# A change to a kernel

A Trainium2 kernel in raw Bass. Each change is traced through the code before it is run; then its result is given, and at the end why.

## The inputs

From the reference program:

~~~python
kernel_name = 'mk_adaln_ffn_d2_seqx_r4_6b55d6'
~~~

The reference program's inputs, by name, type and shape:

~~~text
x: float32 [16, 256, 512]
cond_2048: float32 [16, 512]
L0_cond_rms_weight: float32 [512]
L0_cond_Wk: float32 [512, 512]
L0_cond_Wo: float32 [512, 512]
L0_cond_ln_gamma: float32 [512]
L0_cond_ln_beta: float32 [512]
L0_ffn_w1: float32 [2048, 512]
L0_ffn_w2: float32 [2048, 512]
L0_ffn_w3: float32 [512, 2048]
L1_ffn_Wr: float32 [512, 8]
L1_ffn_We: float32 [8, 512, 512]
L1_ffn_be: float32 [8, 512]
~~~

## The kernel

This version passes the check below. Parts that the changes do not touch are left out, as marked.

~~~python
from contextlib import ExitStack
import concourse.bass as bass
from concourse import mybir
F32 = mybir.dt.float32
F32R = mybir.dt.float32r
BF16 = mybir.dt.bfloat16
I16 = mybir.dt.int16
I32 = mybir.dt.int32
U32 = mybir.dt.uint32
ALU = mybir.AluOpType
ACT = mybir.ActivationFunctionType
AX = mybir.AxisListType
P = 128
QD = 32
NQ = P // QD
# ... lines 16 to 18 left out
def adaln_ffn_moe(nc, x, cond, taps, rms_w, WkT, WoT, gamma, beta, w1T, w2T, w3T, Wr, We, be, out):
    B, S, D = x.shape
    FF = w1T.shape[1]
    E = We.shape[0]
    K = taps.shape[1]
    TOK = B * S
    NT = TOK // P
    TB = S // P
    BLK = 8
    NBLK = B * BLK
    KD = D // P
# ... lines 30 to 32 left out
    NI = D // NQ
    OB = 16
    CB = S // OB
    NCB = B * CB
    HB2 = NCB // 2
    NJ = D // 64
    BH = B // 2
    GI = 4
    NG = 64 // GI
    PADW = 3 * OB
    KEEP = 12
    RING = 8
    WCOUNT = float(D * FF)
    NK = 2 * NT
    MT = NK - 2 + E - 1
    UN = 4
# ... lines 49 to 55 stand in the diff
    CC = NK // 4
    assert K == OB and QD == 2 * OB and NCB == 2 * P and NT % RING == 0 and GI % 4 == 0
    assert S // BLK == QD and TB == 2 and KD == NQ and NBLK == P and K <= QD and D == CH
    assert NJ * OB == P and K * E == P and CB == OB and BH * CB == P
    ctx = ExitStack()
    with ctx:
        def sem(name):
            return ctx.enter_context(nc.semaphore(name))
        def dram(name, shape):
            return nc.dram_tensor(name, shape, F32, kind="Internal").ap()
        proj_d = dram("proj_scratch", (B, D))
        taps_d = dram("taps_scratch", (D, PADW))
        x1_d = out.rearrange("b s d -> (b s) d")
        z_d = nc.dram_tensor("z_scratch", (TOK + 1, ZW), I32, kind="Internal").ap()
# ... lines 70 to 72 left out
        def place(name, at, shape, dt=F32):
            n = 4 if dt in (F32, F32R) else 2
            size = n
            for s in shape[1:]:
                size *= s
            assert at >= 0 and at + size // 4 <= words, (name, at, size, words)
            return nc.alloc_sbuf_tensor_at(name, list(shape), dt, offset=base + 4 * at)
# ... lines 80 to 82 left out
        NI = D // NJ
        XW = place("XW", a_x, [P, 2, NI, CB + 1, BH])
        assert a_x + (NI + IL) * (CB + 1) * BH <= a_w12
# ... lines 86 to 88 left out
        a_bd = a_x + 2 * (CB + 1) * BH * NI
        BD = place("BD", a_bd, [P, NI, NJ, 2, OB])
        IA, IB, IC = (a_w3 - a_bd) // (2 * P), (a_T - a_bd) // (2 * P), (a_T + RING * D - a_bd) // (2 * P)
        assert (IA, IB, IC) == (28, 44, 60)
        a = a_bd + NI * 2 * P
        ST = [place(f"ST{i}", a - 4 * 2 * P + i * D, [P, CB // 2, NI]) for i in range(2)]
        GS = place("GS", a, [P, CB, BH, OB])
        V = place("V", a + BH * S, [P, KD, K, E])
        a_v = a + BH * S
# ... lines 98 to 108 left out
        assert OB * ZP <= (CB + 1) * BH * NI
        a_s = a_h + 4 * FF
        assert a + 2 * FF <= a_s
        Y = [place(f"Y{i}", a_s + D * i, [P, D]) for i in range(3)]
        QT = [QT0, place("QT1", a_s + D * 3, [P, KF, P], BF16)]
        PJ = [place(f"PJ{i}", a_s + D * (5 + i), [P, D]) for i in range(2)]
        X1 = [place(f"X1{i}", a_s + D * 8 + D // 2 * 5 + 2 * D + D * i, [P, D]) for i in range(2)]
        X1T = place("X1T", a_s + D * 7, [P, KD, P])
        JUNK = place("JUNK", a_s + D * 8, [P, D], BF16)
        WkS = place("WkS", a_s, [P, KD, D])
        WoS = place("WoS", a_s + KD * D, [P, KD, D])
        a = a_s + 8 * D
        Iy = [place(f"Iy{i}", a + D // 2 * (1 + i), [P, D], I16) for i in range(2)]
        Qy = [place(f"Qy{i}", a + D // 2 * (1 + i), [P, D], BF16) for i in range(2)]
        QyT = [place(f"QyT{i}", a + D // 2 * (3 + i), [P, KD, P], BF16) for i in range(2)]
        a += D // 2 * 5
        GAM = place("GAM", a, [P, D])
        BET = place("BET", a + D, [P, D])
        STL = place("STL", a - 4 * (D // 2), [P, BH - 2, CB, NI - IL])
        STB = place("STB", a_s + 5 * D, [P, CB, NI])
        TMP = place("TMP", a + 2 * D, [P, FF], I16)
        TMPB = place("TMPB", a + 2 * D, [P, FF], BF16)
        a += 2 * D + FF // 2
        TZ = place("TZ", a, [P, KD, PADW])
        WRT = place("WRT", a + KD * PADW, [P, KD, E])
        SELK = place("SELK", a + KD * PADW + KD * E, [P, E])
        STEP = place("STEP", a + KD * PADW + KD * E + E, [1, E])
        LG0 = place("LG0", a + KD * PADW + KD * E + 2 * E, [P, P])
        assert KD * E + 2 * E + P <= KD * PADW
        a += KD * 2 * PADW
        IDF = place("IDF", a, [P, P])
        IDB = place("IDB", a + P, [P, P], BF16)
        sm = place("sm", a + P + P // 2, [P, 112])
        R = place("R", a_w3, [P, D])
        RT = place("RT", a_w3 + D, [P, KD, P])
        RW = place("RW", a_w3 + 2 * D, [P, D])
# ... lines 145 to 149 left out
        JUNKW = place("JUNKW", a_s + D * 3, [P, FF], BF16)
# ... lines 151 to 154 left out
        MSK = place("MSK", a_w3 + 7 * D + 3 * P, [P, B])
        AMX = place("AMX", a_w3 + 7 * D + 3 * P + B, [P, B])
        DOT, KSS, KRS, SCO, ATC = (sm[:, 64 + i:65 + i] for i in range(5))
        GMX, GSM = sm[0:1, 70:70 + B], EROW[:, 2 * P:2 * P + B]
# ... lines 159 to 173 left out
        NH = 2
        WPART = place("WPART", a_w3 + 7 * D + 3 * P + 2 * B + KD * B, [P, 12])
        NEXP = KD * D
# ... lines 177 to 184 left out
        BEB = place("BEB", 2 * (where[1] + 1) * NEXP, [P, E, D])
# ... lines 186 to 188 left out
        AOH = [place(f"AOH{i}", a_v - BH * S + CC * P // 2 * i, [P, P, CC], BF16) for i in range(2)]
# ... lines 190 to 220 left out
        assert a + MW + MT * UN + 16 <= a_s + 8 * D
        LG, L2, OH1, OH2, CAND, IOE = (place(n, a_s + 8 * D + NR * i, [P, NT, E]) for i, n in
                                       enumerate(("LG", "L2", "OH1", "OH2", "CAND", "IOE")))
        SA = LG
        GE = place("GE", a_s + 8 * D + 4 * NR, [1, MT, E])
        assert MT * E <= 2 * NR + 2 * NT
        a = a_s + 8 * D
# ... lines 228 to 234 left out
        assert a + 56 + UN * E <= a_s + 8 * D + 2 * NR
        a = a_s + 8 * D + 6 * NR
# ... lines 237 to 241 left out
        CUM = place("CUM", a_s + 8 * D + NR, [P, E, NT], BF16)
# ... lines 243 to 261 left out
        assert a <= a_s + 8 * D + 5 * (D // 2) + 2 * D + FF // 2
# ... lines 263 to 276 left out
        st_in, xw_copied, xw_v = [sem(f"st_in{i}") for i in range(2)], sem("xw_copied"), sem("xw_v")
        z_out, z_free = sem("z_out"), sem("z_free")
# ... lines 279 to 293 left out
        g_done, u_done, silu_done, hm_done = (sem(n) for n in ("g_done", "u_done", "silu_done", "hm_done"))
# ... lines 295 to 297 left out
        hint_done, qh_done, down_done, x1_done = (sem(n) for n in ("hint_done", "qh_done", "down_done", "x1_done"))
        bd_zero, bd_zero_v = sem("bd_zero"), sem("bd_zero_v")
        bd_in = [sem(f"bd_in{i}") for i in range(3)]
        conv_done, z_done = sem("conv_done"), sem("z_done")
        route_v, route_e = sem("route_v"), sem("route_e")
# ... lines 303 to 307 left out
        wh_done, w_low, be_in = sem("wh_done"), sem("w_low"), sem("be_in")
# ... lines 309 to 317 left out
        PIECES = [(0, 4), (4, 12), (12, IA), (IA, IB), (IB, IC), (IC, NI)]
        LATE_XW = 2 * (B - 2)
        def group(r):
            return r % NG
        def z_rows(h):
            return bass.AP(z_d.tensor, h * BH * S * ZW, [[OB * ZW, P], [ZW, OB], [1, ZW]])
        def piece_of(g):
            return next(i for i, (first, end) in enumerate(PIECES) if first <= GI * g < end)
# ... lines 326 to 349 left out
        def over(t, first, n):
            return t[:, first:first + n].rearrange("p (o n) -> p o n", o=1).broadcast_to([P, CC, n])
# ... lines 352 to 357 left out
        def _(sp):
# ... lines 359 to 366 left out
            sp.dma_start(RW[:], bass.AP(rms_w.tensor, 0, [[0, P], [1, D]])).then_inc(att_in, 16)
            sp.dma_start(QB[:], bass.AP(cond.tensor, D, [[0, P], [1, D]])).then_inc(att_in, 16)
# ... lines 369 to 371 left out
            sp.dma_start(GAM[:], bass.AP(gamma.tensor, 0, [[0, P], [1, D]])).then_inc(norm_in, 16)
            sp.dma_start(BET[:], bass.AP(beta.tensor, 0, [[0, P], [1, D]])).then_inc(norm_in, 16)
# ... lines 374 to 383 left out
            sp.dma_start(bass.AP(z_d.tensor, TOK * ZW, [[8, D // 8], [1, 8]]), TZ[0:D // 8, 0, 0:8].bitcast(I32)).then_inc(ext_in, 16)
            sp.dma_start(bass.AP(z_d.tensor, TOK * ZW + D, [[2, 1], [1, 2]]), TZ[0:1, 0, 0:2].bitcast(I32)).then_inc(ext_in, 16)
# ... lines 386 to 388 left out
            sp.dma_start(proj_d, PROJ[0:B, :]).then_inc(proj_out, 16)
# ... lines 390 to 392 left out
            def load_pj(b):
                if b >= 3:
                    sp.wait_ge(sum_done, TB * (b - 2))
                sp.dma_start(PJ[b % 2][:], bass.AP(proj_d.tensor, b * D, [[0, P], [1, D]])).then_inc(pj_in[b % 2], 16)
            def store_x1(n):
                sp.wait_ge(x1_done, n + 1)
                sp.dma_start(x1_d[n * P:n * P + P, :], X1[n % 2][:]).then_inc(x1_out[n % 2], 16)
            def load_xr(n):
                if n < KEEP + RING:
                    sp.wait_ge(w_tern, 12)
                else:
                    sp.wait_ge(x1_done, n - RING + 1)
                sp.dma_start(XR[:, n % RING, :], x.rearrange("b s d -> (b s) d")[n * P:n * P + P, :]).then_inc(x_in[n % RING], 16)
            def stage_xw(i):
                b, c = i // 2, i % 2
                for t in range(TB):
                    sp.wait_ge(x1_out[t], 16 * b + 16)
                if i >= 2:
                    sp.wait_ge(xw_copied, i - 1)
                sp.dma_start(ST[c][:], bass.AP(x1_d.tensor, b * S * D + c * (CB // 2) * OB * D,
                                               [[NI, P], [OB * D, CB // 2], [1, NI]])).then_inc(st_in[c], 16)
            def stage_late():
                for t in range(TB):
                    sp.wait_ge(x1_out[t], 16 * (B - 2))
                sp.dma_start(STL[:].rearrange("p b k i -> p (b k) i"),
                             bass.AP(x1_d.tensor, BH * S * D + IL, [[NI, P], [OB * D, (BH - 2) * CB], [1, NI - IL]])).then_inc(st_in[0], 16)
            def stage_last(b):
# ... lines 420 to 426 stand in the diff
                for j in range(NJ):
                    sp.dma_start(BD[j:P:NJ, first:end, j, :, :].rearrange("p i a o -> p i (a o)"),
                                 bass.AP(taps_d.tensor, (j * NI + first) * PADW, [[1, OB], [PADW, end - first], [1, 2 * OB]])) \
                        .then_inc(bd_in[i % 3], 16)
            def store_g(n):
                b, tt = n // TB, n % TB
                if n == 0:
                    sp.wait_ge(ext_in, 48)
                sp.wait_ge(g_read, n + 1)
                sp.dma_start(bass.AP(g_d.tensor, K - 1 + b * (S + OB) + tt * P,
                                        [[E * PITCH - 1, K], [PITCH, E], [1, P]]), GT[n % 2][:]).then_inc(g_out[n % 2], 16)
            def load_gs(b):
                for t in range(TB):
                    sp.wait_ge(g_out[t], 16 * b + 16)
                if b == BH:
                    sp.wait_ge(route_e, 1)
                sp.dma_start(GS[:, :, b % BH, :],
                             bass.AP(g_d.tensor, b * (S + OB), [[PITCH, P], [OB, CB], [1, OB]])).then_inc(gs_in, 16)
            def turn_y(n):
                sp.wait_ge(yqt_done, n + 1)
                if n >= 2:
                    sp.wait_ge(u_done, NH * (n - 1))
                sp.dma_start_transpose(QyT[n % 2][:], Qy[n % 2][:]).then_inc(qyt_in[n % 2], 16)
            def turn_h(n, h):
                k = KF // 2
                sp.wait_ge(qh_done, NH * n + h + 1)
                if n >= 2:
                    sp.wait_ge(down_done, n - 1)
                sp.dma_start_transpose(QT[n % 2][:, k * h:k * h + k, :], Qh[:, P * k * h:P * k * h + P * k]) \
                    .then_inc(qt_in[h][n % 2], 16)
            load_pj(1)
            load_pj(2)
            for c in range(1, 4):
                load_w3(c)
            sp.dma_start(bass.AP(g_d.tensor, 0, [[PITCH, P], [S + OB, B], [1, OB]]),
# ... lines 462 to 475 stand in the diff
                    store_x1(s - 3)
# ... lines 477 to 482 stand in the diff
                    load_xr(s + 5)
                if 4 <= s < NT:
                    stage_xw(s - 4)
                if tile(s - 4) and s - 4 < NT - 1:
                    store_g(s - 4)
# ... lines 488 to 498 stand in the diff
            sp.wait_ge(bd_zero_v, 3)
            sp.wait_ge(bd_in[0], 16 * NJ)
            load_bd(3)
            load_gs(B - 1)
            stage_last(B - 1)
            sp.wait_ge(bd_zero, 6)
            sp.wait_ge(bd_zero_v, 4)
            sp.wait_ge(bd_in[1], 16 * NJ)
            load_bd(4)
# ... lines 508 to 519 stand in the diff
            sp.wait_ge(conv_done, NG + 7)
            load_expert(0)
# ... lines 522 to 528 stand in the diff
            halves = [sp.value_load(FLAG[0:1, m:m + 1], min_val=16, max_val=32) for m in range(LATE)]
            for half in halves:
                sp.wait_ge(z_out, half)
                sp.sem_inc(z_free, 1)
            sp.wait_ge(conv_done, NG + 15)
            load_expert(3)
# ... lines 535 to 542 stand in the diff
            sp.wait_ge(acc_in, 16)
            def rows_of(m, i, _):
                if m == 1:
                    sp.wait_ge(first_done, 2)
                if 0 < m < UN:
                    sp.wait_ge(landed, sp.value_load(BEF4[0:1, m:m + 1], min_val=1, max_val=m + 1))
                if m >= UN:
                    counts = [sp.value_load(BEF[0:1, m, j:j + 1], min_val=16, max_val=scattered(0, MT)) for j in range(UN)]
                    for j, count in enumerate(counts):
                        sp.wait_ge(y_out[j], count)
                sp.sem_inc(rows_free, 1)
            over_slots(rows_of)
            for i in range(UN):
                sp.wait_ge(y_out[i], scattered(i, MT))
            sp.wait_ge(acc_done, 2 * E)
            sp.dma_start(bass.AP(out.tensor, ND * D, [[OB * D, CB], [S * D, BH], [1, D]]), ACC[:]).then_inc(out_done, 16)
            sp.wait_ge(out_done, 16)
        @block.gpsimd
        def _(pool):
# ... lines 562 to 572 left out
            pool.affine_select(out=MSK[:], in_=ONES[:, 0:B], compare_op=ALU.is_ge, fill=0.0, base=0,
                               pattern=[[-BLK, B]], channel_multiplier=1).then_inc(const, 1)
# ... lines 575 to 577 left out
            pool.affine_select(out=MSK[:], in_=MSK[:], compare_op=ALU.is_ge, fill=0.0, base=BLK - 1,
                               pattern=[[BLK, B]], channel_multiplier=-1)
# ... lines 580 to 620 left out
            def y_units(n):
                t = n % 2
                pool.wait_ge(w_step, 8)
                if n >= 2:
                    pool.wait_ge(silu_done, NH * (n - 1))
# ... lines 626 to 629 left out
            def h_scales(n):
                t = n % 2
                pool.wait_ge(hsq_done, NH * (n + 1))
# ... lines 633 to 636 left out
                pool.wait_ge(hmc_done, NH * (n + 1))
# ... lines 638 to 649 left out
            def taps_by_router():
                pool.wait_ge(w_tern, 12)
                pool.wait_ge(taps_in, 32)
                for k in range(KD):
                    i = pool.tensor_tensor(V[:, k], TZ[:, k, OB:2 * OB].rearrange("p (u o) -> p u o", o=1).broadcast_to([P, K, E]),
                                           WRT[:, k, :].rearrange("p (o e) -> p o e", o=1).broadcast_to([P, K, E]), ALU.mult)
                i.then_inc(v_done, 1)
            def stage(s):
                if s <= 0:
                    return
                if s == NT:
                    pool.wait_ge(u_done, NH * NT)
                if tile(s - 1):
                    h_scales(s - 1)
# ... lines 664 to 669 stand in the diff
                    pool.memset(BD[:, IC:NI], 0.0).then_inc(bd_zero, 1)
                if tile(s + 3):
                    rstd(s + 3)
                if tile(s + 2):
                    y_scales(s + 2)
                    y_units(s + 2)
                if tile(s + 4):
                    token_sum(s + 4)
                if s == 2:
                    taps_by_router()
                if s == 4:
                    pool.memset(XW[:, 0, :, 0, :], 0.0).then_inc(bd_zero, 1)
                if s == 18:
                    pool.wait_ge(x1_done, KEEP)
                    pool.memset(XW[:, 1, 0:IL, 0, :], 0.0).then_inc(bd_zero, 1)
# ... lines 685 to 698 left out
            pool.wait_ge(down_done, NT)
            pool.memset(BD[:, IA + 8:IB], 0.0).then_inc(bd_zero, 1)
            pool.wait_ge(x1_done, NT)
            pool.memset(BD[:, IB + 8:IC], 0.0).then_inc(bd_zero, 1)
            for t in range(TB):
                pool.wait_ge(x1_out[t], 16 * B)
            pool.wait_ge(x1t_done, NT)
            pool.iota(IOE[:].bitcast(I32), pattern=[[0, NT], [1, E]], base=0, channel_multiplier=0).then_inc(route_p, 1)
            pool.iota(IOS[:], pattern=[[1, P]], base=0, channel_multiplier=0).then_inc(route_p, 1)
            pool.iota(PIDI[:], pattern=[[0, 1]], base=0, channel_multiplier=1).then_inc(route_p, 1)
            pool.memset(ONB[:], 1.0).then_inc(route_p, 1)
            pool.memset(TRI[:], -1.0).then_inc(route_p, 1)
            pool.wait_ge(route_p, 5)
            pool.affine_select(out=TRI[:], in_=TRI[:], compare_op=ALU.is_ge, fill=0.0, base=0,
                               pattern=[[-1, P]], channel_multiplier=1).then_inc(route_p, 1)
            pool.memset(STEP[:], -1.0).then_inc(route_p, 1)
            pool.wait_ge(route_p, 7)
            pool.memset(STEP[:, 0:1], 4.0)
            pool.memset(STEP[:, 1:2], -3.0)
            pool.memset(STEP[:, 2:3], 1.0)
            pool.memset(STEP[:, 3:4], -3.0)
# ... lines 720 to 725 stand in the diff
                if m >= UZ:
                    pool.wait_ge(gate_done, m - UZ + 1)
                if m < LATE:
                    pool.wait_ge(z_free, m + 1)
                if m == LATE:
                    pool.wait_ge(z_out, 32)
                pool.indirect_dma_start(ZR[m % UZ][:, 0:ZW].bitcast(I32), None, z_d, bass.IndirectOffsetOnAxis(IDG[:, m:m + 1].bitcast(U32), 0)) \
                    .then_inc(zr_in[m % UZ], 16)
            def scatter(m):
                if m == 0:
                    pool.wait_ge(slots_done, 3)
                pool.wait_ge(ys_done, m + 1)
                pool.wait_ge(rows_free, m + 1)
                pool.indirect_dma_start(x1_d, bass.IndirectOffsetOnAxis(IDS[:, m:m + 1].bitcast(U32), 0), YS[m % UN][:], None,
# ... lines 740 to 747 left out
        def _(act):
# ... lines 749 to 769 left out
            nc.scalar.copy(PROJ[0:B, :], bank[4][0:B, :]).then_inc(proj_ev, 1)
# ... lines 771 to 783 left out
            def silu(n, c):
                p = NH * n + c
# ... lines 786 to 791 left out
            def cast_h(n, h):
                half = slice(FF // 2 * h, FF // 2 * h + FF // 2)
                act.wait_ge(hint_done, n + 1)
                nc.scalar.copy(Qh[:, half], Ih[:, half]).then_inc(qh_done, 1)
            def square_h(n, c):
                half = slice(FF // 2 * c, FF // 2 * c + FF // 2)
                act.wait_ge(hm_done, NH * n + c + 1)
# ... lines 799 to 802 left out
            def copy_x1t(n):
                act.wait_ge(x1t_done, n + 1)
                if n:
                    act.wait_ge(g_prod, n)
                nc.scalar.copy(X1T[:].rearrange("p k m -> p (k m)"), X1P).then_inc(x1t_read, 1)
            def copy_g(n):
                act.wait_ge(g_prod, n + 1)
                if n >= 2:
                    act.wait_ge(g_out[n % 2], 16 * (n // 2))
                nc.scalar.copy(GT[n % 2][:], GP7).then_inc(g_read, 1)
            def copy_xw(i):
                b, c = i // 2, i % 2
                rows = NI if b < BH else IL
                act.wait_ge(st_in[c], 16 * (i // 2 + 1))
                nc.scalar.copy(XW[:, b // BH, 0:rows, 1 + CB // 2 * c:1 + CB // 2 * (c + 1), b % BH],
# ... lines 818 to 821 left out
            def stage(s):
# ... lines 823 to 832 left out
                if tile(s - 3) and s <= NT:
                    copy_x1t(s - 3)
# ... lines 835 to 840 left out
                if tile(s - 3) and s <= NT:
                    copy_g(s - 3)
# ... lines 843 to 848 left out
                if 0 <= s - 5 < LATE_XW:
# ... lines 850 to 865 left out
            def evict(r):
                h, i = r // NG, GI * group(r)
                act.wait_ge(conv_done, r + 1)
                if r == 0:
                    act.wait_ge(down_done, NT - 1)
                    for half in range(2):
                        act.wait_ge(qt_in[half][(NT - 1) % 2], 16 * (NT // 2))
                nc.scalar.copy(ZS[h][:, :, 0:D].rearrange("p s (j i) -> p s j i", j=NJ)[:, :, :, i:i + GI],
                               bank[r % 4].rearrange("p (i j o) -> p o j i", i=GI, j=NJ)[:, ::-1]).then_inc(z_done, 1)
            def numbers(q):
                act.wait_ge(boh_done, 2 * q + 1)
                if q >= 2:
                    act.wait_ge(tab_done, q - 1)
                for c in range(listed(q)):
                    i = nc.scalar.activation(BOH[q % 2][:, c, 0, :], BOX[q % 2][:, c, :], ACT.Copy, scale=float(c + 1 + CC * (q // 2)))
                    if c % 4 == 3 or c == listed(q) - 1:
                        i.then_inc(num_done, 1)
# ... lines 883 to 894 stand in the diff
                    copy_g(NT - 1)
                    act.wait_ge(g_read, NT)
                    nc.scalar.dma_start(bass.AP(g_d.tensor, K - 1 + (B - 1) * (S + OB) + (TB - 1) * P,
                                                [[E * PITCH - 1, K], [PITCH, E], [1, P]]), GT[(NT - 1) % 2][:]).then_inc(g_out[(NT - 1) % 2], 16)
                if r == 8:
                    copy_lg(1)
                if r == 10:
                    act.wait_ge(route_v, 4)
                    nc.scalar.copy(ION[:], IOSB[:].rearrange("p (m o) -> p m o", o=1).broadcast_to([P, P, CC])).then_inc(route_e, 1)
                if r == 12:
                    act.wait_ge(route_v, VM2)
                    nc.scalar.activation(EX[:], M2[:], ACT.Exp).then_inc(route_e, 1)
                if r == 18:
                    act.wait_ge(zdt_done, 1)
# ... lines 909 to 911 left out
                if r in (27, 29):
                    high((r - 27) // 2)
            act.wait_ge(z_out, 16)
            act.wait_ge(gates_in, 2)
            act.wait_ge(z_done, 2 * NG)
            nc.scalar.dma_start(z_rows(1), ZS[1][:, :, 0:ZW].bitcast(I32)).then_inc(z_out, 16)
            def z_high(m, i):
                t = i % 2
                act.wait_ge(trz_done, m + 1)
                if m >= 2:
                    act.wait_ge(exp_done, m - 1)
                nc.scalar.copy(ZH[t][:].rearrange("p k m -> p (k m)"), bank[4 + t]).then_inc(zh_done, 1)
            z_high(0, 0)
            high(2)
            def slot(m, i, _):
                if m + 1 < MT and m + 1 != LATE:
# ... lines 928 to 935 stand in the diff
                if m + 1 == LATE:
                    z_high(m + 1, (i + 1) % UN)
            over_slots(slot)
        @block.vector
        def _(dve):
            def weight_abs(w, c):
                dve.wait_ge(w_in[w][c], 16)
                nc.vector.tensor_reduce(WPART[:, 4 * w + c:4 * w + c + 1], (stage0, stage1)[w][:, c, :], AX.X, ALU.add,
                                        apply_absolute_value=True).then_inc(w_absv, 1)
            def mean(w):
                dve.wait_ge(w_tot, w + 1)
                nc.vector.tensor_reduce(WSUM[w], bank[6][:, 4 * w:4 * w + 4], AX.X, ALU.add).then_inc(w_step, 1)
                dve.wait_ge(w_step, 4 * w + 1)
# ... lines 949 to 989 left out
            nc.vector.tensor_tensor(er, row, GMX.rearrange("o (b k) -> o b k", k=1).broadcast_to([1, B, BLK]),
# ... lines 991 to 996 left out
            nc.vector.tensor_tensor(ROWS[:].rearrange("o (b k) -> o b k", k=BLK), ee,
                                    GMX.rearrange("o (b k) -> o b k", k=1).broadcast_to([1, B, BLK]),
# ... lines 999 to 1042 left out
            def h_mul(n, c):
                p, half = NH * n + c, slice(FF // 2 * c, FF // 2 * c + FF // 2)
                dve.wait_ge(u_done, p + 1)
                dve.wait_ge(silu_done, p + 1)
                if n >= 2:
                    dve.wait_ge(hsq_done, NH * (n - 1))
                nc.vector.tensor_tensor(H[n % 2][:, half], SG[c][:], UP[c].rearrange("p a c -> p (a c)"), ALU.mult) \
                    .then_inc(hm_done, 1)
            def h_max(n, c):
                half = slice(FF // 2 * c, FF // 2 * c + FF // 2)
                dve.wait_ge(hm_done, NH * n + c + 1)
                nc.vector.tensor_reduce(HMC[n % 2][:, c:c + 1], H[n % 2][:, half], AX.X, ALU.max,
                                        apply_absolute_value=True).then_inc(hmc_done, 1)
            def h_quant(n):
# ... lines 1057 to 1060 left out
                nc.vector.tensor_scalar(Ih[:], H[n % 2][:], HQ[n % 2], QMAX, ALU.mult, ALU.min).then_inc(hint_done, 1)
            def x1_add(n):
                t = n % 2
                dve.wait_ge(down_done, n + 1)
# ... lines 1065 to 1070 left out
            def copy_last(b):
                dve.wait_ge(st_in[1], 16 * (LATE_XW // 2 + 1 + b - (B - 2)))
                nc.vector.tensor_copy(XW[:, 1, :, 1:1 + CB, b % BH], STB[:].rearrange("p k i -> p i k")).then_inc(xw_v, 1)
            WORK = {1: [(2, 2), (2, 3)]}
            def stage(s):
# ... lines 1076 to 1083 left out
                    y_max(s + 2)
                if tile(s - 1):
                    h_quant(s - 1)
                if tile(s):
                    h_mul(s, 0)
                    h_max(s, 0)
                for w, c in WORK.get(s, ()):
                    ternary(w, c)
                if tile(s + 3):
                    norm(s + 3)
                if tile(s):
                    h_mul(s, 1)
                    h_max(s, 1)
                if tile(s + 2):
# ... lines 1098 to 1107 stand in the diff
                    dve.wait_ge(const, 8)
                    nc.vector.tensor_reduce(SELK[:], IDF[:].rearrange("p (k e) -> p e k", e=E), AX.X, ALU.add).then_inc(const, 1)
            first_sum(0)
            stats(0)
            center(0)
            first_sum(1)
            stats(1)
            norm(0)
            y_max(0)
            center(1)
            norm(1)
            y_max(1)
            mean(1)
            y_quant(0)
# ... lines 1122 to 1142 left out
            nc.vector.memset(BD[:, IA:IA + 8], 0.0).then_inc(bd_zero_v, 1)
            nc.vector.memset(BD[:, IB:IB + 8], 0.0).then_inc(bd_zero_v, 1)
            for t in range(TB):
                dve.wait_ge(x1_out[t], 16 * B)
# ... lines 1147 to 1151 left out
            def low(e):
                dve.wait_ge(wh_done, e + 1)
                nc.vector.tensor_tensor(W2[:, where[e], 1], WRAW[e][:], W2[:, where[e], 0].bitcast(F32), ALU.subtract).then_inc(w_low, 1)
# ... lines 1155 to 1172 left out
            copy_last(B - 1)
# ... lines 1174 to 1208 left out
            v(nc.vector.scalar_tensor_tensor(out=upto[:], in0=STA.rearrange("p (o e) -> p o e", o=1).broadcast_to([P, NT, E]),
                                             scalar=float(P), in1=bank[4][:, 0:NR].rearrange("p (e n) -> p n e", n=NT),
                                             op0=ALU.mult, op1=ALU.add))
            for k, oh in enumerate((OH1, OH2)):
                v(nc.vector.tensor_tensor(CAND[:], oh[:], upto[:], ALU.mult))
                v(nc.vector.tensor_reduce(POS[:, NT * k:NT * k + NT], CAND[:], AX.X, ALU.add))
            v(nc.vector.tensor_scalar(MTI[:], POS[:], 1.0 / P, 0.5 / P - 0.5, ALU.mult, ALU.add))
            nc.vector.tensor_copy(MTB[:], MTI[:])
            v(nc.vector.scalar_tensor_tensor(out=SLB[:], in0=MTI[:], scalar=-float(P), in1=POS[:], op0=ALU.mult, op1=ALU.add))
            gates(1)
            dve.wait_ge(route_e, 3)
            dve.wait_ge(conv_done, NG + 3)
            for q in range(NK // CC):
                h = q % 2
                if q >= 2:
                    dve.wait_ge(tab_done, q - 1)
                    dve.wait_ge(num_done, NUMS * (q - 1))
                nc.vector.tensor_tensor(BOX[h][:], over(IOSB, 0, MT), along(MTB, q, MT), ALU.is_equal).then_inc(boh_done, 1)
                dve.wait_ge(boh_done, 2 * q + 1)
                nc.vector.tensor_scalar(BOH[h][:, :, 1, :], BOX[h][:], PIDX[h], None, ALU.mult).then_inc(boh_done, 1)
                nc.vector.tensor_tensor(AOH[h][:], ION[:], columns(SLB, q, P), ALU.is_equal).then_inc(oh_done, 1)
                if q == 1:
                    dve.wait_ge(zdh_done, 1)
                    nc.vector.tensor_tensor(ZDL[:].rearrange("p k m -> p (k m)"), bank[6],
                                            ZDH[:].rearrange("p k m -> p (k m)").bitcast(F32), ALU.subtract).then_inc(zdl_done, 1)
            v(nc.vector.tensor_tensor(GE[:], IOSF[0:1, 0:MT].rearrange("p (m o) -> p m o", o=1).broadcast_to([1, MT, E]),
                                      END[0:1, :].rearrange("p (o e) -> p o e", o=1).broadcast_to([1, MT, E]), ALU.is_ge))
            dve.wait_ge(route_p, 8)
            v(nc.vector.scalar_tensor_tensor(out=HEND[:], in0=STA[0:1, :], scalar=float(P),
                                             in1=bank[5][0:1, CH // 2:CH // 2 + NR].rearrange("p (e n) -> p e n", n=NT)[:, :, OB - 1],
                                             op0=ALU.mult, op1=ALU.add))
            v(nc.vector.memset(HSTEP[:], 0.0))
            v(nc.vector.tensor_tensor(HSTEP[:, 0:E - 1], HEND[:, 1:E], HEND[:, 0:E - 1], ALU.subtract))
            v(nc.vector.tensor_tensor(HSUM[:], GE[:, 0:UN, :], HSTEP[:].rearrange("p (o e) -> p o e", o=1).broadcast_to([1, UN, E]), ALU.mult))
# ... lines 1243 to 1263 left out
            v(nc.vector.tensor_scalar(IDS[:], PART, 1.0 / BH, 0.5 / BH - 0.5, ALU.mult, ALU.add))
            v(nc.vector.tensor_scalar(half, PART, 1.0 / P, 0.5 / P - 0.5, ALU.mult, ALU.add))
            v(nc.vector.tensor_scalar(TTOK[:], half, float(P - OB), None, ALU.mult))
            v(nc.vector.scalar_tensor_tensor(out=TTOK[:], in0=IDS[:], scalar=1.0 - OB * BH, in1=TTOK[:], op0=ALU.mult, op1=ALU.add))
# ... lines 1268 to 1270 left out
            low(0)
# ... lines 1272 to 1288 left out
            def acc_expert(e):
                n = e
                if n == 0:
                    dve.wait_ge(acc_in, 16)
                else:
                    dve.wait_ge(acc_done, n)
                dve.wait_ge(dense_done, n + 1)
                nc.vector.scalar_tensor_tensor(out=ACC[:], in0=bank[6 + n % 2], scalar=GD[:, e:e + 1], in1=ACC[:],
                                               op0=ALU.mult, op1=ALU.add).then_inc(acc_done, 1)
            def acc_bias(e):
                dve.wait_ge(acc_done, E + e)
                nc.vector.scalar_tensor_tensor(out=ACC[:], in0=BEB[:, e, :], scalar=GD[:, e:e + 1], in1=ACC[:],
                                               op0=ALU.mult, op1=ALU.add).then_inc(acc_done, 1)
            def z_low(m, i):
                t, zr = i % 2, ZR[m % UZ]
                dve.wait_ge(zh_done, m + 1)
                if m >= 2:
                    dve.wait_ge(exp_done, m - 1)
                nc.vector.tensor_tensor(ZL[t][:].rearrange("p k m -> p (k m)"), bank[4 + t],
                                        ZH[t][:].rearrange("p k m -> p (k m)").bitcast(F32), ALU.subtract).then_inc(zl_done, 1)
                nc.vector.tensor_scalar(SG2[i][:], KSL[:, m:m + 1], zr[:, D + 1:D + 2], zr[:, D:D + 1],
                                        ALU.mult, ALU.add).then_inc(gate_done, 1)
            z_low(0, 0)
            low(1)
# ... lines 1313 to 1325 stand in the diff
                    nc.vector.sem_inc(landed, 1)
                nc.vector.tensor_tensor(YS[i][:], bank[i], BEB[:, bass.ds(e, 1), :].rearrange("p o d -> p (o d)"),
                                        ALU.add).then_inc(bank_read, 1)
                if m == 0:
                    dve.wait_ge(turned, 1)
# ... lines 1331 to 1339 stand in the diff
                elif 0 <= m - 2 * E < E:
                    acc_bias(m - 2 * E)
            over_slots(slot, lambda m, n: registers(TEXP[0:1, m:n], mybir.EngineType.DVE, 0, E - 1))
        @block.tensor
        def _(pe):
            def weight_total(w):
                pe.wait_ge(w_abs, (2, 5, 9)[w])
                pe.wait_ge(w_absv, (2, 3, 3)[w])
                if w:
                    pe.wait_ge(w_step, 4 * w - 3)
                nc.tensor.matmul(bank[6][:, 4 * w:4 * w + 4], ONES[:], WPART[:, 4 * w:4 * w + 4],
                                 start=True, stop=True).then_inc(w_tot, 1)
            pe.wait_ge(const, 8)
            for c in range(NT // NQ):
# ... lines 1354 to 1385 left out
            nc.tensor.matmul(bank[4][0:B, :], AMX[:], RWO[:], start=True, stop=True).then_inc(proj_pe, 1)
            weight_total(1)
            def up(n, c):
                t, p = n % 2, NH * n + c
# ... lines 1390 to 1412 left out
                i.then_inc(u_done, 1)
            def down(n):
# ... lines 1415 to 1421 left out
                i.then_inc(down_done, 1)
# ... lines 1423 to 1439 left out
            def pick(h):
                pe.wait_ge(const, 9)
                pe.wait_ge(gs_in, 16 * BH * (h + 1))
                pe.wait_ge(g_read, NT if h else 20)
                for o in range(OB):
                    i = nc.tensor.matmul(LP[:, E * o:E * o + E], GS[:, :, :, o].rearrange("p k b -> p (k b)"), SELK[:],
                                         start=True, stop=True)
                i.then_inc(pre_done, 1)
            def conv(r):
                h, g = r // NG, group(r)
                if r == 0:
                    pe.wait_ge(xw_copied, 2 * BH)
                    pe.wait_ge(bd_zero, 1)
                    pe.wait_ge(silu_done, NH * NT)
                if r == 2:
# ... lines 1455 to 1462 stand in the diff
                    pe.wait_ge(z_done, r - 3)
                for i in range(GI):
                    for part in range(2):
                        rows = XW[:, h, GI * g + i, 1 - part:1 - part + CB, :].rearrange("p k b -> p (k b)")
                        x = nc.tensor.matmul(bank[r % 4][:, P * i:P * i + P], rows, BD[:, GI * g + i, :, 1 - part, :],
                                             start=(part == 0), stop=(part == 1))
                x.then_inc(conv_done, 1)
            def stage(s):
                if tile(s):
                    if s == 1:
                        weight_total(2)
                    up(s, 0)
                    if tile(s - 3):
# ... lines 1476 to 1532 left out
            def dense(n, first=0, last=KD):
                e = n
                pe.wait_ge(w_low, n + 1)
                if n == 0:
                    pe.wait_ge(zdl_done, 1)
                if n == 2:
                    pe.wait_ge(first_done, 2)
                if n >= 2:
                    pe.wait_ge(acc_done, n - 1)
                for k in range(first, last):
                    for j, (zz, part) in enumerate(((ZDH, 0), (ZDH, 1), (ZDL, 0))):
                        x = nc.tensor.matmul(bank[6 + n % 2], zz[:, k, :], W2[:, where[e], part, k, :],
                                             start=(k == 0 and j == 0), stop=(k == KD - 1 and j == 2))
                if last == KD:
                    x.then_inc(dense_done, 1)
# ... lines 1548 to 1555 left out
            dense(0)
            def slot(m, i, q):
                if m == 0:
                    pe.wait_ge(first_done, 1)
                if m + 1 < MT and m + 1 != LATE:
                    turn_r(m + 1, (i + 1) % UN)
                pe.wait_ge(zl_done, m + 1)
                if m < E:
                    pe.wait_ge(w_low, m + 1)
                if m < UN:
                    pe.wait_ge(z_done, 2 * NG - UN + 1 + m)
                for k in range(KD):
                    for n, (zz, part) in enumerate(((ZH, 0), (ZH, 1), (ZL, 0))):
                        x = nc.tensor.matmul(bank[i], zz[i % 2][:, k, :], W2[:, bass.ds(q, 1), part, k, :].rearrange("p o d -> p (o d)"),
                                             start=(k == 0 and n == 0), stop=(k == KD - 1 and n == 2))
                x.then_inc(exp_done, 1)
                if m == 0:
                    pe.wait_ge(acc_done, 1)
# ... lines 1574 to 1582 stand in the diff
            over_slots(slot, lambda m, n: registers(TPLC[0:1, m:n], mybir.EngineType.PE, 0, 10))
def kernel(**inputs):
    import numpy as np
    import concourse.bacc as bacc
    from concourse.bass_utils import run_bass_kernel_spmd
    arrays = {
        "x": inputs["x"],
        "cond": inputs["cond_2048"],
        "taps": np.asarray(inputs["cond_2048"]).T,
        "rms_w": inputs["L0_cond_rms_weight"],
        "WkT": np.asarray(inputs["L0_cond_Wk"]).T,
        "WoT": np.asarray(inputs["L0_cond_Wo"]).T,
        "gamma": inputs["L0_cond_ln_gamma"],
        "beta": inputs["L0_cond_ln_beta"],
# ... lines 1597 to 1601 left out
        "be": inputs["L1_ffn_be"],
# ... lines 1603 to 1613 left out
~~~

## The check

Each version is built for the chip and then run in the instruction-level simulator with its race detector on. The run must end, and the outputs must be finite and agree with the reference within bounds. A version can fail by a data race, a semaphore race, a deadlock, NaN or inf, wrong values, a read of memory that it has not written, or a refusal by the build. The simulator fills memory that was never written with NaN and refuses most reads of bytes that still belong to an earlier tile.

## Change 1, to the kernel above

~~~diff
--- before.py
+++ after.py
@@ -49,7 +49,7 @@
     UZ = 7
     ZW = D + 2
     ZP = D + 8
-    LATE = 3
+    LATE = 2
     IL = 56
     PITCH = B * (S + OB)
     ND = OB - 1
@@ -420,7 +420,7 @@
                 for t in range(TB):
                     sp.wait_ge(x1_out[t], 16 * b + 16)
                 if b == B - 1:
-                    sp.wait_ge(xw_v, 2)
+                    sp.wait_ge(xw_v, 1)
                 sp.dma_start(STB[:], bass.AP(x1_d.tensor, b * S * D, [[NI, P], [OB * D, CB], [1, NI]])).then_inc(st_in[1], 16)
             def load_bd(i):
                 first, end = PIECES[i]
@@ -462,14 +462,10 @@
                          TZ[:, 0, 0:OB].rearrange("p (o u) -> p o u", o=1).broadcast_to([P, B, OB])).then_inc(ext_in, 16)
             def stage(s):
                 if s == NT:
-                    sp.wait_ge(u_done, NH * NT)
-                    stage_late()
                     sp.wait_ge(taps_out, 16)
                     sp.wait_ge(bd_zero_v, 1)
                     load_bd(0)
                     store_x1(s - 3)
-                    sp.wait_ge(bd_zero_v, 2)
-                    load_bd(1)
                 if tile(s + 1):
                     turn_y(s + 1)
                 if tile(s - 3) and s != NT:
@@ -477,6 +473,9 @@
                 if tile(s - 1):
                     turn_h(s - 1, 0)
                     turn_h(s - 1, 1)
+                if s == NT:
+                    sp.wait_ge(bd_zero_v, 2)
+                    load_bd(1)
                 if s % TB == 0 and TB < (s + 6) // TB < B:
                     load_pj((s + 6) // TB)
                 if KEEP <= s + 5 < NT:
@@ -488,11 +487,10 @@
                 if 6 <= s <= 32 and s % TB == 0 and s != 22:
                     for b in (BH, BH + 1) if s == 24 else ((s - 6) // TB,):
                         load_gs(b)
-                if s == NT:
+                if s == NT + 1:
+                    stage_last(B - 2)
                     sp.wait_ge(bd_zero, 3)
                     load_bd(2)
-                if s == NT + 1:
-                    stage_last(B - 2)
             pipeline(stage)
             load_gs(B - 2)
             sp.wait_ge(bd_zero, 5)
@@ -508,12 +506,16 @@
             sp.wait_ge(bd_zero, 4)
             sp.wait_ge(bd_in[2], 16 * NJ)
             load_bd(5)
+            stage_late()
             sp.wait_ge(x1t_done, NT)
             sp.dma_start(ACC[:], bass.AP(out.tensor, ND * D, [[OB * D, CB], [S * D, BH], [1, D]])).then_inc(acc_in, 16)
             def load_expert(e):
                 if e >= E // 2:
                     sp.wait_ge(wh_done, e - E // 2 + 1)
                 sp.dma_start(WRAW[e][:], We[e].rearrange("(k p) f -> p k f", p=P)).then_inc(w_in[1][e % (E // 2)], 16)
+            def load_bias(first, end):
+                sp.dma_start(BEB[:, first:end, :].rearrange("p e d -> p (e d)"),
+                             bass.AP(be.tensor, first * D, [[0, P], [1, (end - first) * D]])).then_inc(be_in, 16)
             sp.wait_ge(z_done, NG)
             sp.wait_ge(gates_in, 1)
             sp.dma_start(z_rows(0), ZS[0][:, :, 0:ZW].bitcast(I32)).then_inc(z_out, 16)
@@ -522,7 +524,7 @@
             sp.wait_ge(z_out, 16)
             sp.wait_ge(zdt_done, 1)
             load_expert(1)
-            sp.dma_start(BEB[:].rearrange("p e d -> p (e d)"), bass.AP(be.tensor, 0, [[0, P], [1, E * D]])).then_inc(be_in, 16)
+            load_bias(0, LATE)
             sp.wait_ge(conv_done, NG + 11)
             load_expert(2)
             sp.wait_ge(slots_done, 1)
@@ -535,8 +537,9 @@
             sp.wait_ge(conv_done, 2 * NG)
             sp.wait_ge(tab_done, NK // CC)
             sp.wait_ge(first_done, 1)
+            sp.wait_ge(z_out, 32)
+            load_bias(LATE, E)
             load_expert(4)
-            sp.wait_ge(z_out, 32)
             load_expert(5)
             load_expert(6)
             load_expert(7)
@@ -664,6 +667,7 @@
                 if tile(s - 1):
                     h_units(s - 1)
                 if s == NT:
+                    pool.wait_ge(hint_done, NT)
                     pool.memset(BD[:, 12:IA], 0.0).then_inc(bd_zero, 1)
                     pool.wait_ge(xw_copied, LATE_XW)
                     pool.memset(XW[:, 1, IL:NI, 0, :], 0.0)
@@ -720,6 +724,8 @@
             pool.memset(STEP[:, 4:5], -4.0)
             pool.memset(STEP[:, 5:6], 2.0)
             pool.memset(STEP[:, 7:8], 0.0).then_inc(route_p, 1)
+            pool.wait_ge(st_in[0], 16 * (LATE_XW // 2 + 1))
+            pool.tensor_copy(XW[:, 1, IL:NI, 1:1 + CB, 0:BH - 2], STL[:].rearrange("p b k i -> p i k b")).then_inc(bd_zero, 1)
             pool.wait_ge(ext_in, 48)
             pool.wait_ge(slots_done, 2)
             def gather(m):
@@ -883,12 +889,10 @@
             def high(e):
                 act.wait_ge(w_in[1][e % (E // 2)], 16 * (2 + 2 * e // E))
                 nc.scalar.copy(W2[:, where[e], 0], WRAW[e][:]).then_inc(wh_done, 1)
+            copy_x1t(NT - 2)
+            copy_g(NT - 2)
             for r in range(2 * NG):
                 evict(r)
-                if r == 0:
-                    copy_x1t(NT - 2)
-                if r == 1:
-                    copy_g(NT - 2)
                 if r == 2:
                     copy_x1t(NT - 1)
                 if r == 3:
@@ -928,8 +932,8 @@
                     z_high(m + 1, (i + 1) % UN)
                 if m == 0:
                     high(3)
-                if LATE <= m < LATE + E // 2:
-                    high(E // 2 + m - LATE)
+                if 3 <= m < 3 + E // 2:
+                    high(E // 2 + m - 3)
                 act.wait_ge(bank_read, m + 1)
                 act.wait_ge(gate_done, m + 1)
                 nc.scalar.activation(YS[i][:], YS[i][:], ACT.Copy, scale=SG2[i][:]).then_inc(ys_done, 1)
@@ -1098,10 +1102,8 @@
                     y_quant(s + 2)
                 if s == NT - 1:
                     nc.vector.memset(BD[:, 0:4], 0.0).then_inc(bd_zero_v, 1)
+                if s == NT:
                     nc.vector.memset(BD[:, 4:12], 0.0).then_inc(bd_zero_v, 1)
-                if s == NT:
-                    dve.wait_ge(st_in[0], 16 * (LATE_XW // 2 + 1))
-                    nc.vector.tensor_copy(XW[:, 1, IL:NI, 1:1 + CB, 0:BH - 2], STL[:].rearrange("p b k i -> p i k b")).then_inc(xw_v, 1)
                 if s == NT + 1:
                     copy_last(B - 2)
                 if s == 4:
@@ -1313,13 +1315,15 @@
             def slot(m, i, e):
                 if m + 1 < MT and m + 1 != LATE:
                     z_low(m + 1, (i + 1) % UN)
-                if LATE <= m < LATE + E // 2:
-                    low(E // 2 + m - LATE)
-                if m < E // 2:
+                if 3 <= m < 3 + E // 2:
+                    low(E // 2 + m - 3)
+                if m < LATE:
                     acc_expert(m)
+                if m == LATE:
+                    acc_expert(E // 2 - 1)
                 dve.wait_ge(exp_done, m + 1)
-                if m == 0:
-                    dve.wait_ge(be_in, 16)
+                if m in (0, LATE):
+                    dve.wait_ge(be_in, 16 if m == 0 else 32)
                 if m >= UN:
                     dve.wait_ge(y_out[i], 16 * (m // UN))
                 if UN <= m < 2 * UN - 1:
@@ -1331,9 +1335,10 @@
                     nc.vector.tensor_copy(BEF4[:], bank[6][0:1, UN * MT:UN * MT + UN])
                     nc.vector.tensor_copy(BEF[:].rearrange("o m j -> o j m"), bank[6][0:1, 0:UN * MT].rearrange("o (j m) -> o j m", j=UN)) \
                         .then_inc(first_done, 1)
-                if m < 2:
+                if m < LATE:
                     low(m + 2)
                 if m + 1 == LATE:
+                    acc_expert(LATE)
                     z_low(m + 1, (i + 1) % UN)
                 if 0 <= m - E - 1 < E // 2:
                     acc_expert(m - E - 1 + E // 2)
@@ -1455,8 +1460,8 @@
                     pe.wait_ge(hm_done, NH * NT)
                 if r == NG:
                     pe.wait_ge(xw_copied, LATE_XW)
-                    pe.wait_ge(xw_v, 3)
-                    pe.wait_ge(bd_zero, 4)
+                    pe.wait_ge(xw_v, 2)
+                    pe.wait_ge(bd_zero, 7)
                 if r < NG:
                     pe.wait_ge(bd_in[piece_of(g) % 3], 16 * NJ * (1 + piece_of(g) // 3))
                 if r >= 4:
@@ -1574,9 +1579,10 @@
                     for j in range(UN + 1):
                         x = nc.tensor.matmul(bank[6][0:1, MT * j:MT * j + MT], BEFF[:, j:j + 1], IDF[:, 0:MT], start=True, stop=True)
                     x.then_inc(turned, 1)
-                if m < E // 2 - 1:
+                if m < LATE:
                     dense(m + 1)
                 if m + 1 == LATE:
+                    dense(E // 2 - 1)
                     turn_r(m + 1, (i + 1) % UN)
                 if 0 <= m - E < E // 2:
                     dense(m - E + E // 2)
~~~

### Trace

1. Hunks in order.
- `LATE` 3 to 2: flag waits, `z_free`, bias split, slot schedule.
- `stage_last(B - 1)`: waits `xw_v` 1, not 2.
- SP stage: `stage_late()` and its `u_done` wait leave `s == NT`; `load_bd(1)` goes after `turn_h`; `load_bd(2)` goes to `s == NT + 1`, after `stage_last(B - 2)`.
- SP tail: `stage_late()` follows `load_bd(5)`; `load_bias` is new.
- SP: `BEB` loads in two parts on `be_in`; the wait for `z_out` 32 moves up.
- Pool: a `hint_done` wait before the `BD[:, 12:IA]` memset; a new copy STL to XW after `STEP`, `bd_zero` +1.
- ACT: `copy_x1t(NT - 2)` and `copy_g(NT - 2)` move ahead of `evict(0)`; `high` is keyed to 3.
- DVE: `BD[:, 4:12]` memset moves to `s == NT`; the STL copy is removed; `acc_expert` is rescheduled, and `low` keeps its slots.
- PE: `xw_v` 2 and `bd_zero` 7 at `r == NG`; `dense` is rescheduled.

2. Shapes. `KD == NQ` gives D = 512. `CB == OB` with OB = 16 gives S = 256. `NCB == 2 * P` gives B = 16, so BH = 8 and NT = 32. `K * E == P` with K = 16 gives E = 8. NJ = 8, the second NI = 64, NG = 16.

3. `xw_v` counts. The removed DVE copy made value 1. Now `copy_last(14)` makes 1 and `copy_last(15)` makes 2. `stage_last(15)` overwrites STB after `xw_v` 1, which is the end of the read by `copy_last(14)`. PE waits 2 at r = 16. Closed.

4. `bd_zero` counts. s = 4 gives 1, s = 18 gives 2, `BD[:, 12:IA]` gives 3, `BD[:, IC:NI]` gives 4, the `IA + 8` memset 5, the `IB + 8` memset 6, the new copy 7. PE waits 7 before conv(16). Closed for the readers of XW half 1.

5. `st_in` counts. LATE_XW = 28, so `st_in[0]` reaches 16 * 14 from `stage_xw` and 16 * 15 from `stage_late`. Pool waits 16 * 15. `copy_last(14)` waits 16 * 15 on `st_in[1]`. These match. The data in HBM is stored: `stage_late` waits `x1_out` at 16 * 14 for both parities.

6. Is the Pool copy legal? Source and destination are both SBUF fp32, each with 128 partitions from dim 0. The free dims are i 8, k 16, b 6 on both sides. The Trainium skill warns that consecutive Pool instructions do not synchronise the Q7 cores; this copy reads bytes written by a DMA behind a semaphore, and each core keeps to its own partitions. Closed.

7. Could the new tail deadlock? SP reaches `stage_late` after `bd_in[2]` and `bd_zero` 4, neither of which needs conv(16). Pool then copies and raises 7; PE passes conv(16). No cycle in the printed lines.

8. Is STL's memory free at the later time? STL is placed at `a - 4 * (D // 2)` with a = a_s + 8D + 5 * 256. It therefore starts at word a_s + 8D + 256. Its shape [128, 6, 16, 8] takes 768 words, so it ends at a_s + 8D + 1024.
At s = NT its neighbours were `Iy`/`Qy` (+256 to +768) and `QyT0` (+768 to +1024), hence the removed `u_done` wait. Later, `turn_h(31, ...)` through `qh_done` follows the up matmuls of every tile, so those old readers are finished.

9. The routing tensors are `LG, L2, OH1, OH2, CAND, IOE` at `a_s + 8 * D + NR * i`. The view `bank[4][:, 0:NR].rearrange("p (e n) -> p e n", n=NT)`, beside shapes [P, NT, E], gives NR = 256 words. L2 holds +256 to +512, OH1 +512 to +768, OH2 +768 to +1024. These three are exactly STL's 768 words.

10. What orders the DVE writes of L2, OH1 and OH2 against the new STL accesses? In the old code DVE itself consumed STL at s = NT, and the routing came later in its own stream. Now the accesses are a DMA issued by SP and a read by Pool. The signals after them are `st_in[0]` 16 * 15, `bd_zero` 7, and whatever follows conv(16). `route_p` 8 is raised by `STEP[:, 7:8]`, ahead of the Pool copy, so `dve.wait_ge(route_p, 8)` does not cover it.

11. Could DVE be held by conv(16)? ACT at r = 12 does `act.wait_ge(route_v, VM2)` and then the Exp of M2. evict(13) follows that wait, and conv(17) needs `z_done` 14. Routing up to VM2 therefore cannot depend on conv(17). The printed wait `dve.wait_ge(conv_done, NG + 3)` comes after `tensor_tensor(CAND[:], oh[:], upto[:], ...)` has already read OH1 and OH2. Whatever the missing lines wait for, they are unchanged, and the old code had no `bd_zero` 7 to wait for.

12. Could an SP event order it? Before `stage_late` SP issues `load_gs(15)` and `stage_last(15)`; DVE needs the latter for `copy_last(15)`. Both precede `stage_late`, so they order nothing after it. SP's next signals, `acc_in` and the expert loads, are consumed in the printed code by `low` and `acc_expert`, after the routing. The writes of L2, OH1 and OH2 stand in lines left out; their names, and their use in CAND, place them between `LG` being filled and the printed CAND loop. DVE may write them while STL is being filled or read. Either the DMA destroys routing values or DVE destroys x1 rows before Pool copies them. The accesses to the shared bytes have no order.

13. Remaining schedule with LATE = 2. At m = 0 PE runs dense(1); at m = 1 it runs dense(2) and dense(3). dense(3) waits `acc_done` 2, met by `acc_expert(1)` at the start of DVE slot 1, and `w_low` 4, met by `low(3)` at its end. DVE then runs `acc_expert(2)`, and `acc_expert(3)` at m = 2. This does not cycle.

14. Bias. Slots 0 and 1 wait `be_in` 16, slot 2 waits 32, and the second load is issued after `z_out` 32. A slot number below 2 pairs with an expert below 2 if experts advance by at most one per slot, as `w_low` m + 1 also suggests. No separate fault is shown.

15. ACT's early `copy_x1t(30)` and `copy_g(30)` wait for PE products of tiles 29 and 30 and for `g_out[0]` at 16 * 15. PE's matching order is in lines left out; no cycle appears in print.

16. Weighing: counts, operands and the slot schedule hold. The deferred STL staging lies on the same words as L2, OH1 and OH2, and its completion is signalled only toward conv(16). The forecast is a data race in SBUF between the STL DMA or Pool copy and the DVE routing writes. The remaining doubt is an unseen wait among the omitted routing lines.

Verdict before the run: it fails with a data race (chance of passing: 17 in 100).

### Result

The version failed with a data race.

~~~text
RaceCondition: Single-core race (core 0)
WRITE(STL_92) without proper synchronization with prior op WRITE(OH1_175) which is DVE instruction #463, but this WRITE is only synchronized with DVE instructions through #444. The current op is SDMA packets on HWDGE queue of SP (qSPDynamicHW) engines 0,1,2,3,4,5,6,7,8,9,10,11,12,13,14,15 (#345 on engine 0).
Prior Instruction I-8672 : DVE TensorTensor wait:S[route_v]>=17 out=[dt.float32@OH1_175_set:[[256, 128], [1, 256]]] in=[dt.float32@LG_173_set:[[256, 128], [1, 256]], dt.float32@M1_193_set:[[32, 128], [1, 32], [0, 8]]] op=AluOpType.is_equal  update:S[route_v]++1
Current Instruction I-997 :  SP DMACopy wait:S[x1_out1]>=224 out=[dt.float32@STL_92_set:[[768, 128], [8, 96], [1, 8]]] in=[dt.float32@out_x_set+1048632:[[64, 128], [8192, 96], [1, 8]]] queue=qSPDynamicHW mode=Copy oob_is_err=True cce_op=AluOpType.bypass single_packet=False ant_dge_precooked=True  update:S[st_in0]+=16
~~~

## Trying a fix

Step 12 found it: the DMA from `stage_late()` (`STL_92`, I-997) is ordered only through DVE #444, while #463 writes `OH1_175`. DVE needs `bd_zero` 7 before routing. Step 14 may have missed a kindred slip: no printed line orders the second `be_in` DMA after the first.

~~~diff
--- before.py
+++ after.py
@@ -539,4 +539,5 @@
             sp.wait_ge(first_done, 1)
             sp.wait_ge(z_out, 32)
+            sp.wait_ge(be_in, 16)
             load_bias(LATE, E)
             load_expert(4)
@@ -1145,4 +1146,5 @@
             nc.vector.memset(BD[:, IA:IA + 8], 0.0).then_inc(bd_zero_v, 1)
             nc.vector.memset(BD[:, IB:IB + 8], 0.0).then_inc(bd_zero_v, 1)
+            dve.wait_ge(bd_zero, 7)
             for t in range(TB):
                 dve.wait_ge(x1_out[t], 16 * B)
~~~

`bd_zero` 7 follows both the STL DMA and the Pool read, so the later L2, OH1 and OH2 writes are ordered. SP needs `bd_zero_v` 4 and `xw_v` 1, both raised before the new DVE wait, so no printed cycle forms. Waiting for `be_in` 16 orders the second bias load. The remaining risk is an omitted line in which PE or ACT needs DVE before `stage_late()`, or another overlap. Chance of passing: 77 in 100.

The patched version passed the check.

The run confirms, in the simulator and not on a chip, that the two waits together pass. The wait for `bd_zero` 7 cures the fault; it gives up the overlap of `copy_last(B - 1)` and the DVE work after it with the STL staging. The `be_in` wait was not run alone and no message named that pair: the "kindred slip" of step 14 rests on left-out lines and is not proven.

## Why change 1 failed

The rule is that a write to bytes that another agent still fills or reads must be ordered by signals after that agent's last access; the Trainium skill's overview calls unsynchronised access to the same memory a real hazard. Before the change, DVE itself waited for the load and copied STL ahead of its routing, and the `route_v` waits within the routing, such as the one in the message, showed that copy complete before OH1 was written. On a chip, x1 rows may replace routing masks, or DVE may overwrite x1 rows before Pool copies them.

The trace in hindsight. Steps 9, 10 and 12 decided it, and they hold: the word ranges coincide, and the copy's move to Pool left the accesses without an order. One detail of step 12 is wrong without changing its finding: the signals of the expert loads are awaited by ACT in `high`, and `low` waits for `wh_done`. Step 9 did not list `CUM`, which is placed at `a_s + 8 * D + NR` and so also lies on STL's words. The unseen wait that step 16 still allowed for was not there. The L2, OH2 and Pool-read pairs were not reported. The patched version keeps the slot schedule and split bias of steps 13 and 14 and the early ACT copies of step 15, and its pass supports their closings in the simulator; for the bias it was run here with the added `be_in` wait. In step 14 only slot 0 waits for `be_in` 16; slot 1 is covered by DVE's program order. The step also did not examine whether the second load's `be_in` increments are ordered after that wait or after the first load's increments; either order would be enough, and no printed line of the changed version shows one.

To carry over. When a staging load is moved later or its consumer moves to another engine, compute the buffer's word range, list every tensor that later takes those words, and check that each of their writes is ordered after the buffer's last use; the old consumer's own waits may have been the only protection.
